# A change to a kernel

A Trainium2 kernel in raw Bass. Each change is traced through the code before it is run; then its result is given, and at the end why.

## The reference

~~~python
import numpy as np
import jax
import jax.numpy as jnp
def _softmax(x, axis=-1):
    return jax.nn.softmax(x, axis=axis)
def _gelu(x):
    return jax.nn.gelu(x, approximate=True)
def _silu(x):
    return jax.nn.silu(x)
def _sigmoid(x):
    return jax.nn.sigmoid(x)
def _layernorm(x, axis=-1, eps=1e-05):
    m = jnp.mean(x, axis=axis, keepdims=True)
    v = jnp.var(x, axis=axis, keepdims=True)
    return (x - m) / jnp.sqrt(v + eps)
def _scatter_add(tgt, idx, src, axis=0):
    return tgt.at[idx].add(src)
def _segment_sum(src, seg, n):
    return jax.ops.segment_sum(src, seg, n)
kernel_name = 'mk_adj_resnorm_d2_adj_r2_f3fcbd'
def setup_inputs(seed: int=0):
    np.random.seed(seed)
    _w = jnp.asarray
    def _rec_inputs():
        import jax
        import jax.numpy as jnp
        _gk = jax.random.key(seed)
        x = 7.22e-05 + 1 * jax.random.normal(jax.random.fold_in(_gk, 1), (16, 512, 128), jnp.float32)
        _a = jax.random.bernoulli(jax.random.fold_in(_gk, 2), 0.03125, (512, 512))
        _a = jnp.logical_or(_a, jnp.swapaxes(_a, -1, -2))
        _a = jnp.logical_or(_a, jnp.eye(512, dtype=bool))
        _af = _a.astype(jnp.float32)
        _af = _af * jax.random.uniform(jax.random.fold_in(_gk, 3), (512, 512), jnp.float32, 0.05, 0.000976562)
        adj = _af
        return (x, adj)
    x, adj = _rec_inputs()
    def _L0_gnn_setup():
        import jax, jax.numpy as jnp
        import numpy as np
        N_STEPS = 8
        SPATIAL_SCALE = 1.0
        key = jax.random.key(seed)
        ks = jax.random.split(key, 6)
        B, N, D = (32, 512, 128)
        x = jax.random.normal(ks[0], (B, N, D), dtype=jnp.float32)
        adj_mx = jax.random.uniform(ks[1], (N, N), dtype=jnp.float32) / N
        alpha_train = jnp.ones((N,), dtype=jnp.float32)
        w = jnp.eye(D, dtype=jnp.float32) + 0.01 * jax.random.normal(ks[2], (D, D), dtype=jnp.float32)
        d = jax.random.uniform(ks[3], (D,), dtype=jnp.float32)
        fc_in_w = jax.random.normal(ks[4], (D, D), dtype=jnp.float32) * (1.0 / np.sqrt(D))
        fc_in_b = jnp.zeros((D,), dtype=jnp.float32)
        return {'x': x, 'adj_mx': adj_mx, 'alpha_train': alpha_train, 'w': w, 'd': d, 'fc_in_w': fc_in_w, 'fc_in_b': fc_in_b, 'vt': 0}
    _L0_gnn_all = _L0_gnn_setup()
    _L0_gnn_in = {k: v for k, v in _L0_gnn_all.items() if k in ('alpha_train', 'w', 'd', 'fc_in_w', 'fc_in_b')}
    del _L0_gnn_all
    def _L1_gnn_setup():
        import jax, jax.numpy as jnp
        import numpy as np
        B, N, D_IN, HID, D_OUT = (64, 512, 128, 128, 128)
        key = jax.random.key(seed)
        kf, ka, kw1, kw2 = jax.random.split(key, 4)
        features = jax.random.normal(kf, (B, N, D_IN), dtype=jnp.float32)
        A = jax.random.uniform(ka, (N, N), dtype=jnp.float32)
        A = 0.5 * (A + A.T)
        lim1 = float(np.sqrt(6.0 / (D_IN + HID)))
        lim2 = float(np.sqrt(6.0 / (HID + D_OUT)))
        W1 = jax.random.uniform(kw1, (D_IN, HID), minval=-lim1, maxval=lim1, dtype=jnp.float32)
        b1 = jnp.zeros((HID,), jnp.float32)
        W2 = jax.random.uniform(kw2, (HID, D_OUT), minval=-lim2, maxval=lim2, dtype=jnp.float32)
        b2 = jnp.zeros((D_OUT,), jnp.float32)
        return {'features': features, 'A': A, 'W1': W1, 'b1': b1, 'W2': W2, 'b2': b2}
    _L1_gnn_all = _L1_gnn_setup()
    _L1_gnn_in = {k: v for k, v in _L1_gnn_all.items() if k in ('W1', 'b1', 'W2', 'b2')}
    del _L1_gnn_all
    return {'x': x, 'adj': adj, 'L0_gnn_alpha_train': _L0_gnn_in['alpha_train'], 'L0_gnn_w': _L0_gnn_in['w'], 'L0_gnn_d': _L0_gnn_in['d'], 'L0_gnn_fc_in_w': _L0_gnn_in['fc_in_w'], 'L0_gnn_fc_in_b': _L0_gnn_in['fc_in_b'], 'L1_gnn_W1': _L1_gnn_in['W1'], 'L1_gnn_b1': _L1_gnn_in['b1'], 'L1_gnn_W2': _L1_gnn_in['W2'], 'L1_gnn_b2': _L1_gnn_in['b2']}
def reference(x, adj, L0_gnn_alpha_train, L0_gnn_w, L0_gnn_d, L0_gnn_fc_in_w, L0_gnn_fc_in_b, L1_gnn_W1, L1_gnn_b1, L1_gnn_W2, L1_gnn_b2):
    import jax
    import jax.numpy as jnp
    def _L0_gnn_ref(x, adj_mx, alpha_train, w, d, fc_in_w, fc_in_b, vt):
        import jax, jax.numpy as jnp
        import numpy as np
        N_STEPS = 8
        SPATIAL_SCALE = 1.0
        x0 = jax.lax.stop_gradient(x)
        h = jnp.einsum('bnd,ed->bne', x, fc_in_w) + fc_in_b
        alph = jax.nn.sigmoid(alpha_train)[:, None]
        d_clamped = jnp.clip(d, 0.0, 1.0)
        w_eff = w * d_clamped @ w.T
        dt = jnp.float32(SPATIAL_SCALE / N_STEPS)
        def euler_step(h, _):
            ax = jnp.einsum('nm,bmd->bnd', adj_mx, h)
            f = alph * 0.5 * (ax - h) + h @ w_eff - h + x0
            return (h + dt * f, None)
        h, _ = jax.lax.scan(euler_step, h, None, length=N_STEPS)
        return h
    def _L1_gnn_ref(features, A, W1, b1, W2, b2):
        import jax, jax.numpy as jnp
        import numpy as np
        B, N, D_IN, HID, D_OUT = (64, 512, 128, 128, 128)
        deg = jnp.sum(A, axis=0) + jnp.sum(A, axis=1) - jnp.diagonal(A)
        d_inv_sqrt = jnp.where(deg > 0, jax.lax.rsqrt(deg), 0.0)
        L = jnp.diag(deg) - A
        L_norm = d_inv_sqrt[:, None] * L * d_inv_sqrt[None, :]
        _, U = jnp.linalg.eigh(L_norm)
        agg = jnp.einsum('mn,bnd->bmd', U.T, features)
        h = jax.nn.relu(agg @ W1 + b1)
        out = h @ W2 + b2
        return jnp.einsum('nm,bmd->bnd', U, out)
    x = _layernorm(x + _L0_gnn_ref(x, adj, L0_gnn_alpha_train, L0_gnn_w, L0_gnn_d, L0_gnn_fc_in_w, L0_gnn_fc_in_b, 0), axis=-1)
    x = _layernorm(x + _L1_gnn_ref(x, adj, L1_gnn_W1, L1_gnn_b1, L1_gnn_W2, L1_gnn_b2), axis=-1)
    return x
_drawn_inputs = setup_inputs
def setup_inputs(seed=0):
    import zlib
    import numpy as np
    out = dict(_drawn_inputs(seed))
    spreads = {'L0_gnn_alpha_train': (1.0, 0.2),
     'L0_gnn_fc_in_b': (0.0, 0.1),
     'L1_gnn_b1': (0.0, 0.1),
     'L1_gnn_b2': (0.0, 0.1)}
    factors = {}
    for name, (base, spread) in spreads.items():
        noise = np.random.default_rng([zlib.crc32(name.encode()), seed]).standard_normal(out[name].shape)
        drawn = base * np.exp(spread * noise) if base else spread * noise
        out[name] = jnp.asarray(drawn.astype(out[name].dtype))
    for name, factor in factors.items():
        out[name] = (out[name] * factor).astype(out[name].dtype)
    return out
~~~

## The kernel

This version passes the check below. Parts that the changes do not touch are left out, as marked.

~~~python
import math
import numpy as np
import concourse.bass as bass
from concourse import mybir
from contextlib import ExitStack
F32 = mybir.dt.float32
ALU = mybir.AluOpType
ACT = mybir.ActivationFunctionType
AX = mybir.AxisListType
P = 128
N = 512
T = N // P
D = 128
B = 16
C = B * D
STEPS = 8
BINOMIAL = [[math.comb(n, i) for i in range(STEPS + 1)] for n in range(STEPS + 1)]
DT = 1.0 / STEPS
LEVELS = [2, 4, 8, 16, 32, 64, 128, 256, 512]
PACKED = [b for b in LEVELS if b < P]
PRODUCTS_FROM = 32
NORMS_FROM = 292
EPS = 2.0 ** -24
LN_EPS = 1e-5
TINY = 1e-34
BIG = 1024.0
CHAIN = 8
PANEL = 16
SPARK = 1e-16
STEP3 = 3
EULER_GROUPS = 127
EULER_UNITS = 551
STREAMS = {4: (2, 3, 5), 3: (2, 2, 4), 2: (0, 0, 1), 1: (0, 0, 0)}
BY_TENSOR = 5
NEWTON = 5
SAFE = 2.0 ** -12
INV = 7
# ... lines 38 to 60 left out
    def __init__(self, eng, sem):
        self.eng, self.sem, self.n = eng, sem, 0
    def __call__(self, ins):
        self.post(ins)
        self.sync()
    def post(self, ins):
        ins.then_inc(self.sem, 1)
        self.n += 1
    def sync(self):
        self.eng.wait_ge(self.sem, self.n)
    def mark(self, ins):
        self.post(ins)
        return self.n
    def wait(self, number):
        self.eng.wait_ge(self.sem, number)
    def restart(self):
        self.sync()
        self.eng.sem_clear(self.sem)
        self.n = 0
def take(eng, sem):
    eng.wait_ge(sem, 1)
    eng.sem_clear(sem)
def wide(ap, n):
    return ap.unsqueeze(2).broadcast_to([ap.shape[0], ap.shape[1], n])
def eig_gnn(nc, x, adj, alpha, w, d, fcw, fcb, W1, b1, W2, b2, consts, out, stop=99):
    ctx = ExitStack()
    with ctx:
        def sb(name, shape):
            return ctx.enter_context(nc.sbuf_tensor(name, shape, F32))
        def sem(name):
            return ctx.enter_context(nc.semaphore(name))
        ps = [ctx.enter_context(nc.psum_tensor(f"ps{i}", [P, N], F32)) for i in range(8)]
        ident = sb("ident", [P, P + 1])
        iota = sb("iota", [P, N])
        G = sb("G", [P, STEPS, P])
# ... lines 96 to 101 left out
        before = sb("before", [P, T, N])
        notafter = sb("notafter", [P, T, N])
        ones = sb("ones", [P, P])
# ... lines 105 to 122 left out
        A = sb("A", [P, T, N])
        AsT = sb("AsT", [P, T, N])
        UR = sb("UR", [P, 2 * T * N])
        U = UR[:, 0:T * N].rearrange("p (t n) -> p t n", t=T)
# ... lines 127 to 129 left out
        m1 = sb("m1", [P, T, N])
# ... lines 131 to 138 left out
        lam = sb("lam", [P, T])
# ... lines 140 to 245 left out
        unit_variances_ready = sem("unit_variances_ready")
        unit_deviations_ready = sem("unit_deviations_ready")
        back_chain = sem("back_chain")
        result_written = sem("result_written")
        couplings_z_ready = sem("couplings_z_ready")
        z_rows_ready = sem("z_rows_ready")
        coupled_rows_ready = sem("coupled_rows_ready")
        permutation_ready = sem("permutation_ready")
        sorted_rows_ready = sem("sorted_rows_ready")
        sorted_vectors_ready = sem("sorted_vectors_ready")
        z_squares_ready = sem("z_squares_ready")
        z_roots_ready = sem("z_roots_ready")
        basis_ready = sem("basis_ready")
# ... lines 259 to 270 left out
        lanes = sb("lanes", [P, 48, T])
        split = ctx.enter_context(nc.sbuf_tensor("split", [P, 4, 2 * T], BF16))
        blocks = sb("blocks", [P, 6, T])
        rows = [hT[:, i * 540:i * 540 + N + 2] for i in range(15)]
        perm16 = h[:, 1, 0:T * N // 2].bitcast(BF16).rearrange("p (t n) -> p t n", t=T)
        inv = h[:, 0, :].rearrange("p (t n) -> p t n", t=T)
# ... lines 277 to 290 left out
        m2w = h[:, 3, :].rearrange("p (t n) -> p t n", t=T)
        U_row = h[:, 2, N:2 * N]
        own_m = h[:, 2, 2 * N:2 * N + 3 * P].rearrange("p (a b) -> p a b", a=3)
        NPART = 3
        m1w = m1[:, :, :].rearrange("p t n -> p (t n)")
        lnr = hT[:, 4 * N:4 * N + 6 * T * B].rearrange("p (q i) -> p q i", q=6)
        GROUPS = B // 4
        lnu = AsT[:, 0, 0:6 * GROUPS * T * 4].rearrange("p (q u b) -> p q u b", q=6, b=4)
        def back_unit(u):
            grp, m = u // T, u % T
            return grp, m, slice(grp * N, (grp + 1) * N)
        def back_units_at(n):
            grp, m = (n - 6) // 4, (n - 6) % 4
            return [grp * T + m] if n >= 6 and grp < GROUPS - 1 else []
# ... lines 305 to 311 left out
        UT = junk_a[:, :]
        feat = [m3[:, 0, :], m3[:, 1, :]]
        hid = [m3[:, 2, :], m3[:, 3, :]]
        def windows(b):
            wl = max(b, P)
            return [(w, wl, range(w // P, (w + wl) // P)) for w in range(0, N, wl)]
        def window(b, j):
            wl = max(b, P)
            w0 = j * P // wl * wl
            return slice(w0, w0 + wl)
        NOTE = small[:, 23:24]
        S0, RN, Q, RQ, HK, RB, SG, GT, GZ, INVB, NINVB, U1, TMP, P0, BETAQ, RB0, HAL = (small[:, i:i + 1] for i in range(17))
        NA, CY = small[:, 44:49], small[:, 50:52]
        XN, N2, AL = (NA[:, i:i + 1] for i in (2, 3, 4))
        corr, y, z, ucN, tcol, y0, acorr, yq = (c4[:, i, :] for i in range(8))
        MB, SPART, MBS = small[:, 32:33], small[:, 33:34], small[:, 34:36]
        scratch = [junk[:, :], eye[:, :, :].rearrange("p a b -> p (a b)"), leafsel[:, :], iota[:, :]]
        panel_rows = [junk_a[0:2 * PANEL, :], qrow[0:2 * PANEL, :]]
        mats = [A, Vt]
        def tiles_on(k):
            return slice((k + 1) // P, T)
        def window_of(k):
            tp = (k + 1) // P
            return tp, T - tp, (k + 1) % P
        def panels():
            for kb in range(PANEL, N - 1, PANEL):
                tp, n_on, pp = window_of(kb)
                if kb + 3 + n_on < N - 1:
                    yield kb, tp, n_on
# ... lines 341 to 345 left out
        def panel_stage(k):
            kb = k - k % PANEL
            if kb in panel_at and k - kb < 3 + panel_at[kb][2]:
                return (kb, k - kb) + panel_at[kb]
            return None
        def column_of(k, tiles, s):
            return pairs[:, tiles, k, s]
# ... lines 353 to 371 left out
        def euler_units(k):
            return units_of[k]
        SCALES_AT = NORMS_FROM + 2 * T * B + 4
        def takes_norm(k):
            return NORMS_FROM <= k <= NORMS_FROM + 2 * T * B or SCALES_AT + 4 <= k < SCALES_AT + 4 + T * B
        def product_by_tensor(k):
            return window_of(k)[1] == 1 or BY_TENSOR <= window_of(k)[1]
# ... lines 379 to 391 left out
        def _(sp):
            sp.dma_start(m1[:, :, :], adj.rearrange("(j p) n -> p j n", p=P)).then_inc(adj_loaded, 16)
            sp.dma_start(ident[:, :], consts["c_ident"]).then_inc(tables_loaded, 16)
            sp.dma_start(lower[:, :], consts["c_lower"]).then_inc(tables_loaded, 16)
# ... lines 396 to 413 left out
            if stop <= 4:
                sp.wait_ge(new_vectors_stored, len(LEVELS))
                return
            for u in range(GROUPS * T):
# ... lines 418 to 423 left out
        def _(pe):
# ... lines 425 to 437 left out
            def spread(bank, column, t=0):
                for j in range(t, T):
                    last = nc.tensor.transpose(bank[:, j * P:(j + 1) * P], column[:, j:j + 1].broadcast_to([P, P]),
                                               ident[:, 0:P])
                return last
            pe.wait_ge(inverse_roots_ready, 1)
            spread(ps[0], c4[:, 10, :]).then_inc(inverse_roots_row_ready, 1)
            def euler():
# ... lines 446 to 466 left out
                nc.tensor.matmul(ps[6 + n % 2][:, tile(0)], wTd[:, :], wT[:, :], start=True, stop=False)
                nc.tensor.matmul(ps[6 + n % 2][:, tile(0)], ident[:, 0:P], cI[:, :], start=False, stop=True).then_inc(euler_ready, 1)
                n += 1
                yield
# ... lines 471 to 570 left out
            def reflected_product(k):
                tp, n_on, pp = window_of(k)
                if n_on >= 2:
                    pe.wait_ge(z_ready, k + 1)
                    nc.tensor.matmul(ps[4][:, 64:65], ones[:, :], SPART, start=True, stop=True).then_inc(s_ready, 1)
                else:
                    pe.wait_ge(zq_ready, k + 1)
                    nc.tensor.matmul(ps[4][:, 64:66], z[:, 0:1].broadcast_to([P, P]), flat[:, tp, 2 * k:2 * k + 4:3],
                                     start=True, stop=True).then_inc(s_ready, 1)
            def keep_clock(halves):
                for _ in range(halves):
                    nc.tensor.matmul(ps[1][:, 0:2 * P].rearrange("p (a d) -> p a d", a=2), ident[:, 0:P],
                                     ident[:, 0:P].unsqueeze(1).broadcast_to([P, 2, P]), start=True, stop=True)
# ... lines 584 to 593 left out
                def pivot_row():
                    if npend:
                        pe.wait_ge(r_ready, k)
                        nc.tensor.matmul(ps[4][:, 0:2 * npend], over(one), flat[:, tp, 2 * first:2 * k],
                                         start=True, stop=True).then_inc(pivot_row_ready, 1)
# ... lines 599 to 739 left out
            def coupling_rows(li):
                b = LEVELS[li]
                pe.wait_ge(couplings_z_ready, li + 1)
                if b < P:
                    nw = T * b
                    nc.tensor.matmul(ps[0][:, 0:nw], own[:, li, :], own_rhs[:, 0:nw], start=True, stop=True)
                    nc.tensor.matmul(ps[1][:, 0:nw], own[:, li, :], own_rhs[:, nw:2 * nw],
                                     start=True, stop=True).then_inc(z_rows_ready, 1)
                else:
                    spread(ps[0], lam)
                    spread(ps[1], lanes[:, 0, :]).then_inc(z_rows_ready, 1)
# ... lines 751 to 852 left out
            def back(u):
                grp, m, cols = back_unit(u)
                pe.wait_ge(mlp_stored, 4 * grp + 4)
                pe.wait_ge(vectors_t_stored, T)
                if u >= 2:
                    pe.wait_ge(back_stored, 4 * (u - 1))
                for j in range(T):
                    last = nc.tensor.matmul(ps[6 + u % 2][:, :], A[:, j, m * P:(m + 1) * P], h[:, j, cols],
                                            start=(j == 0), stop=(j == T - 1))
                last.then_inc(back_ready, 1)
# ... lines 863 to 985 left out
        def _(act):
# ... lines 987 to 1019 left out
            def euler():
# ... lines 1021 to 1030 left out
                nc.scalar.activation(fcwT[:, :], ps[6 + n % 2][:, tile(1)], ACT.Copy)
                nc.scalar.activation(wTd[:, :], ps[6 + n % 2][:, tile(0)], ACT.Copy, scale=dcol[:, 0:1]).then_inc(euler_stored, 1)
                n += 1
                yield
                for i in range(1, STEPS + 1):
                    act.wait_ge(euler_ready, n + 1)
                    nc.scalar.activation(powers[i], ps[6 + n % 2][:, tile(0)], ACT.Copy, scale=DT if i == 1 else 1.0).then_inc(euler_stored, 1)
                    n += 1
                    yield
# ... lines 1040 to 1101 left out
            for k in range(N - 1):
# ... lines 1103 to 1106 left out
                if n_on > 1:
                    act.wait_ge(x_ready, k + 1)
                    nc.scalar.activation(column_of(k, slice(tp + 1, T), 0), column_of(k, slice(tp + 1, T), 1), ACT.Copy)
                    nc.scalar.activation(pairs[:, tp, k, 0:1], pairs[:, tp, k, 1:2], ACT.Copy, scale=below).then_inc(xm_ready, 1)
                for _ in range(euler_units(k - 1)[2] if k else 0):
                    next(state, None)
# ... lines 1113 to 1123 left out
                if final:
                    nc.scalar.activation(pairs[:, tp, N - 1, 0:1], ident[:, 0:1], ACT.Copy, scale=0.0).then_inc(unit_cleared, 1)
                if k and window_of(k - 1)[0] != tp:
                    nc.scalar.activation(pairs[:, tp - 1, k, 0:1], ident[:, 0:1], ACT.Copy, scale=0.0)
                if not final:
                    after = (k + 2) % P
                    if n_on == 1:
                        act.wait_ge(rq_ready, k + 1)
                        act.wait_ge(y_done, k + 1)
                        nc.scalar.activation(yq[:, 0:1], y[:, 0:1], ACT.Copy, scale=RQ).then_inc(yq_ready, 1)
                    if n_on > 1:
                        act.wait_ge(invb_ready, k + 1)
                        nc.scalar.activation(MB, below, ACT.Copy, scale=INVB).then_inc(mb_ready, 1)
                        act.wait_ge(y_done, k + 1)
                        if after:
                            nc.scalar.activation(tcol[:, 1:n_on], y[:, 1:n_on], ACT.Copy, scale=INVB)
                            act.wait_ge(mb_ready, k + 1)
                            nc.scalar.activation(tcol[:, 0:1], y[:, 0:1], ACT.Identity, scale=MB,
                                                 bias=sparks[:, after, 1:2]).then_inc(t_ready, 1)
                        else:
                            if n_on > 2:
                                nc.scalar.activation(tcol[:, 2:n_on], y[:, 2:n_on], ACT.Copy, scale=INVB)
                            nc.scalar.activation(tcol[:, 1:2], y[:, 1:2], ACT.Identity, scale=INVB,
                                                 bias=sparks[:, 0, 1:2]).then_inc(t_ready, 1)
                        act.wait_ge(rq_ready, k + 1)
                        nc.scalar.activation(yq[:, 0:n_on], y[:, 0:n_on], ACT.Copy, scale=RQ).then_inc(yq_ready, 1)
                    act.wait_ge(u1_ready, k + 1)
                    act.wait_ge(ucn_ready, k + 1)
                    nc.scalar.activation(pairs[:, tp, k, 0:1], ident[:, pp:pp + 1], ACT.Identity, scale=U1,
                                         bias=pairs[:, tp, k, 0:1]).then_inc(u_ready, 1)
                for _ in range(euler_units(k)[1]):
                    next(state, None)
# ... lines 1156 to 1172 left out
            def reflector_copies():
                for s in range(INV):
                    act.wait_ge(bw_ready, s + 1)
                    nc.scalar.activation(WX1, ps[5][:, :], ACT.Copy, scale=-1.0)
                    nc.scalar.activation(WX2, ps[6][:, :], ACT.Copy, scale=-1.0).then_inc(bw_stored, 1)
                    yield
                    act.wait_ge(wbw_ready, s + 1)
# ... lines 1180 to 1182 left out
                for grp in range(T):
# ... lines 1184 to 1187 left out
                    act.wait_ge(wuv_ready, grp + 1)
                    nc.scalar.activation(WX2, ps[6][:, :], ACT.Copy, scale=-1.0).then_inc(wuv_stored, 1)
                    yield
                    act.wait_ge(uwuv_ready, grp + 1)
# ... lines 1192 to 1196 left out
            for li, b in enumerate(LEVELS):
                act.wait_ge(z_squares_ready, li + 1)
                used = slice(1, min(T * b, N) + 1)
                nc.scalar.activation(rows[9][:, used], rows[4][:, used], ACT.Sqrt).then_inc(z_roots_ready, 1)
                act.wait_ge(basis_transposed, li + 1)
                for i in range(T):
                    win = window(b, i)
                    last = nc.scalar.activation(m3[:, i, win], ps[i][:, win], ACT.Copy)
                last.then_inc(basis_t_stored, 1)
                for n in range(NEWTON + 1):
                    act.wait_ge(discriminant_ready, li * (NEWTON + 1) + n + 1)
                    nc.scalar.activation(lanes[:, 43, :], lanes[:, 42, :], ACT.Sqrt).then_inc(discriminant_root_ready, 1)
                    if PRODUCTS_FROM <= b < N:
                        next(copies, None)
                act.wait_ge(square_lengths_ready, li + 1)
                nc.scalar.activation(lanes[:, 30, :], lanes[:, 29, :], ACT.Sqrt).then_inc(lengths_ready, 1)
                act.wait_ge(coefficients_transposed, li + 1)
                for i in range(T):
                    win = window(b, i)
# ... lines 1216 to 1226 left out
            def unit_squares(u):
                grp, m, cols = back_unit(u)
                act.wait_ge(means_ready, u + 1)
                for i in range(4):
                    mine = slice(m * C + grp * N + i * D, m * C + grp * N + (i + 1) * D)
                    nc.scalar.activation(m1w[:, m * N + i * D:m * N + (i + 1) * D], hT[:, mine], ACT.Square, bias=lnu[:, 1, u, i:i + 1],
                                         accum_out=lnu[:, 2, u, i:i + 1]).then_inc(unit_squares_ready, 1)
            def unit_deviation(u):
                act.wait_ge(unit_variances_ready, u + 1)
                nc.scalar.activation(lnu[:, 4, u, :], lnu[:, 3, u, :], ACT.Sqrt).then_inc(unit_deviations_ready, 1)
            for n in range(B + 2):
                if n < B:
                    act.wait_ge(hidden_ready, n + 1)
                    if n >= 2:
                        act.wait_ge(mlp_ready, n - 1)
                    nc.scalar.activation(hid[n % 2], ps[2 + n % 2][:, :], ACT.Relu, bias=b1col[:, 0:1]).then_inc(hidden_stored, 1)
                if 2 <= n < 2 + T:
                    i = n - 2
# ... lines 1245 to 1255 left out
        def _(dve):
            c = Chain(dve, prep_chain)
            nc.vector.memset(ones[:, :], 1.0).then_inc(ones_ready, 1)
            dve.wait_ge(adj_loaded, 16)
            dve.wait_ge(tables_loaded, 16 * 2)
# ... lines 1261 to 1271 left out
            c(ts(pos, deg, 0.0, None, ALU.is_gt))
            ts(dmx, deg, TINY, None, ALU.max).then_inc(degrees_ready, 1)
            dve.wait_ge(degree_roots_ready, 1)
            c(nc.vector.reciprocal(dis, dsq))
# ... lines 1276 to 1306 left out
            def sums(out, tiles, n_on, first, npend, bank, space):
                swapped = bank[:, 0:2 * npend].rearrange("p (l s) -> p l s", s=2)[:, :, ::-1]
                if n_on == 1:
                    return h_.mark(stt(out=space[:, 0:2 * npend].rearrange("p (l s) -> p l s", s=2),
                                       in0=pairs[:, T - 1, first:first + npend, :], scalar=1.0, in1=swapped,
                                       op0=ALU.mult, op1=ALU.mult, accum_out=out[:, 0:1])), None
                mine = space[:, 0:n_on * 2 * npend]
                return h_.mark(tt(mine.rearrange("p (t l s) -> p t l s", t=n_on, s=2), pairs[:, tiles, first:first + npend, :],
                                  swapped.unsqueeze(1).broadcast_to([P, n_on, npend, 2]), ALU.mult)), mine
            def reduced(out, products, n_on):
                number, mine = products
                if n_on == 1:
                    return number
                h_.wait(number)
                return h_.mark(nc.vector.tensor_reduce(out[:, 0:n_on], mine.rearrange("p (t l) -> p t l", t=n_on), AX.X, ALU.add))
# ... lines 1322 to 1346 left out
            def householder(k):
# ... lines 1348 to 1420 left out
                if wide_now:
# ... lines 1422 to 1426 left out
                    h_.wait(has_q)
                    nc.vector.reciprocal(RQ, Q).then_inc(rq_ready, 1)
                    has_ninvb = h_.mark(stt(out=NINVB, in0=P0, scalar=-8.0, in1=RB, op0=ALU.mult, op1=ALU.mult))
                    ts(beta, RN, P0, 2.0, ALU.mult, ALU.mult).then_inc(beta_ready, 1)
# ... lines 1431 to 1433 left out
                else:
# ... lines 1435 to 1440 left out
                    h_.wait(has_q)
                    nc.vector.reciprocal(RQ, Q).then_inc(rq_ready, 1)
                    masks = lower[:, pp:pp + 2][:, ::-1]
                    h_.wait(has_ninvb)
# ... lines 1445 to 1491 left out
            h_.sync()
            nc.vector.tensor_copy(NOTE, ones[:, 0:1]).then_inc(diagonal_ready, 1)
            dve.wait_ge(diagonal_row_ready, 1)
            h_(nc.vector.tensor_copy(drow[:, :], ps[0][:, :]))
            nc.vector.tensor_copy(NOTE, ones[:, 0:1]).then_inc(tridiagonal_ready, 1)
            if stop <= 2:
                return
            def magnitude(out, x):
                return nc.vector.scalar_tensor_tensor(out=out, in0=x, scalar=-1.0, in1=x, op0=ALU.mult, op1=ALU.max)
# ... lines 1501 to 1503 left out
            L = lambda i: lanes[:, i, :]
            U32 = mybir.dt.uint32
            def taken_of(dst, rows_, table, scratch):
                g(tt(scratch, rows_, table, ALU.mult))
                g(nc.vector.tensor_reduce(dst, scratch, AX.X, ALU.add))
            def own_value(dst, src):
                for j in range(T):
                    g.post(stt(out=junk[:, j * P:(j + 1) * P], in0=src[:, j * P:(j + 1) * P], scalar=1.0,
                               in1=ident[:, 0:P], op0=ALU.mult, op1=ALU.mult, accum_out=dst[:, j:j + 1]))
                g.sync()
            sg, ae2, u = qrow, am[:, 0:N], U_row
            ORG = small[:, 20:21]
# ... lines 1516 to 1543 left out
            def triangles_begun():
                dve.wait_ge(gram_ready, 1)
                for grp in range(T):
                    g.post(stt(out=junk[:, grp * P:(grp + 1) * P], in0=ps[7][:, grp * P:(grp + 1) * P], scalar=1.0, in1=ident[:, 0:P],
                               op0=ALU.mult, op1=ALU.mult, accum_out=dg4[:, grp:grp + 1]))
                g.post(tt(WN, gram, four(upper[:, :]), ALU.mult))
                g(tt(WNt, gram, four(lower[:, :]), ALU.mult))
            def triangles_finished():
                g(ts(iv4, dg4, 0.0, None, ALU.is_equal))
                g(stt(out=iv4, in0=dg4, scalar=0.5, in1=iv4, op0=ALU.mult, op1=ALU.add))
                g(nc.vector.reciprocal(iv4, iv4))
                for grp in range(T):
                    g.post(ts(WX[:, grp, :], ident[:, 0:P], iv4[:, grp:grp + 1], None, ALU.mult))
                    g.post(ts(WXt[:, grp, :], ident[:, 0:P], iv4[:, grp:grp + 1], None, ALU.mult))
                g.sync()
                nc.vector.tensor_copy(small[:, 63:64], ones[:, 0:1]).then_inc(triangles_ready, 1)
            four = lambda m: m.unsqueeze(1).broadcast_to([P, T, P])
            gram = ps[7][:, :].rearrange("p (a b) -> p a b", a=T)
            dg4, iv4 = L(46), L(47)
            dve.wait_ge(iota_loaded, 16)
            def couplings_out(li):
                b = LEVELS[li]
                if b < P:
                    nw, z4 = T * b, L(0)
                    lanes_of = lambda i: own_rhs[:, i * nw:(i + 1) * nw].rearrange("p (t c) -> p t c", t=T)
                    table = sel[li].unsqueeze(1).broadcast_to([P, T, b])
                    g.post(tt(lanes_of(0), table, wide(lam[:, :], b), ALU.mult))
                    g(tt(lanes_of(1), table, wide(z4, b), ALU.mult))
                nc.vector.tensor_copy(small[:, 62:63], ones[:, 0:1]).then_inc(couplings_z_ready, 1)
            def spread_out(matrix, lanes_in):
                b = lanes_in.shape[2]
                shape = [P, T, P // b, b]
                li = LEVELS.index(b)
                g(tt(matrix[:, 0:T * P].rearrange("p (t q c) -> p t q c", t=T, c=b), lanes_in.unsqueeze(2).broadcast_to(shape),
                     own[:, li, :].rearrange("p (q c) -> p q c", c=b).unsqueeze(1).broadcast_to(shape), ALU.mult))
            CHANGED = small[:, 28:29]
            changed = dve.alloc_register("changed")
            for li, b in enumerate(LEVELS):
# ... lines 1582 to 1592 left out
                if li == 0:
                    g(nc.vector.tensor_copy(z4, couplings4[:, 0, :]))
                    couplings_out(0)
                    triangles_begun()
                g(nc.vector.memset(edges[:, :, nw + 1:nw + 2], 0.0))
                g.post(nc.vector.memset(rows[7][:, nw + 1:nw + 2], 1.0))
                rho4 = L(11)
                if packed:
                    cuts = ae2[:, cut].rearrange("p (t q) -> p t q", t=T)
                    picked_cuts = junk[:, 0:N // b].rearrange("p (t q) -> p t q", t=T)
                    g(tt(picked_cuts, cuts, own[:, li, 0:P:b].unsqueeze(1).broadcast_to([P, T, P // b]), ALU.mult))
                    g(nc.vector.tensor_reduce(rho4, picked_cuts, AX.X, ALU.add))
                dve.wait_ge(z_rows_ready, li + 1)
# ... lines 1606 to 1659 left out
                if packed:
# ... lines 1661 to 1665 left out
                    g(tt(each(parts16[:, 2 * NPART * nw:(2 * NPART + 1) * nw]), perm, wide(split[:, 3, 0:T], b), ALU.mult))
                nc.vector.tensor_copy(NOTE, ones[:, 0:1]).then_inc(permutation_ready, 1)
                if li == 0:
                    triangles_finished()
# ... lines 1670 to 1684 left out
                def close_pairs(which, d_before, z_before):
                    g.post(tt(t1, ds, d_before, ALU.subtract))
                    g(tt(t2, z2, z_before, ALU.add))
                    g.post(tt(t1, t1, t1, ALU.mult))
                    g(tt(t2, t2, t2, ALU.mult))
                    g.post(tt(t1, t1, z2, ALU.mult))
                    g(tt(each(t2), each(t2), wide(tol2, b), ALU.mult))
                    g(tt(t1, t1, z_before, ALU.mult))
                    g(tt(t1, t1, t2, ALU.is_le))
                    g(tt(which, t1, pv, ALU.mult))
                def rotate_pairs():
                    g.post(nc.vector.tensor_tensor_scan(zz, fl, z2, 0.0, ALU.mult, ALU.add))
                    g(nc.vector.tensor_tensor_scan(w, fl, zd, 0.0, ALU.mult, ALU.add))
                    g(nc.vector.reciprocal(rz, zz))
                    g(tt(t1, w, rz, ALU.mult))
                    g(tt(t1, t1, ds, ALU.subtract))
                    g(tt(t1, t1, fl, ALU.mult))
                    g(tt(dp, t1, ds, ALU.add))
                    close_pairs(newfl, before_of(12), before_of(4))
                    g(tt(t1, newfl, fl, ALU.not_equal))
                    g(nc.vector.tensor_reduce(CHANGED, t1, AX.X, ALU.max))
# ... lines 1706 to 1709 left out
                with dve.If_ne(changed, 0):
                    with dve.Fori(0, CHAIN):
                        g(nc.vector.tensor_copy(fl, newfl))
                        rotate_pairs()
                        g.restart()
                nc.vector.tensor_copy(NOTE, ones[:, 0:1]).then_inc(z_squares_ready, 1)
                dve.wait_ge(z_roots_ready, li + 1)
                zsig, nss = row(5), row(8)
# ... lines 1718 to 1738 left out
                else:
                    for r in range(T):
# ... lines 1741 to 1746 left out
                        g(tt(m2[:, r, most], m2[:, r, most], prod[:, most], ALU.subtract))
                nc.vector.tensor_copy(NOTE, ones[:, 0:1]).then_inc(basis_ready, 1)
                dall = row(12)
                g.post(tt(t1, after_of(7), after_of(7), ALU.mult))
# ... lines 1751 to 1795 left out
                g(tt(g4, g4, nlast, ALU.mult))
                g.post(ts(nact, act4, -1.0, 1.0, ALU.mult, ALU.add))
                g(tt(x1, x1, last4, ALU.mult))
                g(tt(g4, g4, x1, ALU.add))
                g(tt(g4, g4, act4, ALU.mult))
                g(tt(g4, g4, nact, ALU.add))
                g(ts(h4, g4, 0.5, None, ALU.mult))
                wl = b
                Dm = each(flat_of(A[:, :, :])[:, 0:nw]) if packed else A[:, :, 0:b]
                Rm = each(flat_of(inv)[:, 0:nw]) if packed else inv[:, :, 0:b]
                weighted = [each(flat_of(m2w)[:, i * nw:(i + 1) * nw]) for i in range(3)] if packed else []
                all_weighted = flat_of(m2w)[:, 0:3 * nw].rearrange("p (q t) -> p q t", t=b) if packed else None
                def shifted(origin):
                    g(stt(out=far, in0=nact, scalar=-BIG / 3, in1=origin, op0=ALU.mult, op1=ALU.add))
                    if packed:
                        g(tt(Dm, each(dall), wide(far, b), ALU.subtract))
                        g(tt(Dm, Dm, each(pen), ALU.add))
                        return
                    for j in range(T):
                        win = window(b, j)
                        g.post(stt(out=Dm[:, j, :], in0=dall[:, win], scalar=far[:, j:j + 1], in1=pen[:, win],
                                   op0=ALU.subtract, op1=ALU.add))
                    g.sync()
                def secular(at, left, right_gap, keep_bounds):
                    g(tt(Rm, Dm, wide(at, wl), ALU.subtract))
                    g(nc.vector.reciprocal(Rm, Rm))
                    if packed:
                        g(tt(weighted[0], Rm, each(t2), ALU.mult))
                        g(tt(weighted[1], weighted[0], Rm, ALU.mult))
                        g.post(nc.vector.tensor_reduce(lanes[:, 37:39, :].rearrange("p a t -> p (a t)"), all_weighted[:, 0:2 * T, :],
                                                       AX.X, ALU.add))
                    else:
                        for j in range(T):
                            g.post(stt(out=m2w[:, j, 0:wl], in0=Rm[:, j, :], scalar=rho4[:, j:j + 1], in1=zf2[:, window(b, j)],
                                       op0=ALU.mult, op1=ALU.mult, accum_out=sum1[:, j:j + 1]))
                    has_sum1 = g.n
                    g.post(tt(bb, at, way, ALU.mult))
                    if left is not None:
                        g.post(tt(a_, at, left, ALU.add))
                    to_left = at if left is None else a_
                    has_ends = g.n
                    g.wait(has_sum1)
                    if packed:
                        g.post(tt(weighted[2], weighted[1], Rm, ALU.mult))
                    else:
                        for j in range(T):
                            g.post(stt(out=m1[:, j, 0:wl], in0=Rm[:, j, :], scalar=1.0, in1=m2w[:, j, 0:wl],
                                       op0=ALU.mult, op1=ALU.mult, accum_out=sum2[:, j:j + 1]))
                    has_sum2 = g.n
                    g.wait(has_ends)
                    has_side = g.mark(ts(neg, sum1, -1.0, None, ALU.is_lt))
                    g.post(ts(npos, sum1, -1.0, None, ALU.is_ge))
                    g.post(tt(bb, right_gap, bb, ALU.subtract))
                    has_left = g.mark(tt(x2, to_left, way, ALU.mult))
                    g.wait(has_sum2)
                    if packed:
                        g.post(nc.vector.tensor_reduce(sum3, weighted[2], AX.X, ALU.add))
                    else:
                        for j in range(T):
                            g.post(stt(out=m1[:, j, 0:wl], in0=Rm[:, j, :], scalar=1.0, in1=m1[:, j, 0:wl],
                                       op0=ALU.mult, op1=ALU.mult, accum_out=sum3[:, j:j + 1]))
                    has_sum3 = g.n
                    g.wait(has_left)
                    g.post(tt(H, to_left, bb, ALU.mult))
                    has_distances = g.mark(tt(x2, bb, x2, ALU.subtract))
                    g.wait(has_side)
# ... lines 1862 to 1879 left out
                    g(tt(x1, x1, x2, ALU.add))
                    ts(disc, x1, 0.0, None, ALU.max).then_inc(discriminant_ready, 1)
                def moved(at, roots):
                    dve.wait_ge(discriminant_root_ready, roots)
                    g(tt(x1, slp, root, ALU.add))
                    g(ts(x1, x1, TINY, None, ALU.max))
                    g(nc.vector.reciprocal(x1, x1))
                    g(tt(x1, val, x1, ALU.mult))
                    g(stt(out=x1, in0=x1, scalar=-2.0, in1=at, op0=ALU.mult, op1=ALU.add))
                roots_so_far = li * (NEWTON + 1)
                shifted(d4)
                secular(h4, None, g4, False)
                g(tt(side, nlast, act4, ALU.mult))
                g(tt(right, neg, side, ALU.mult))
                g.post(ts(nright, right, -1.0, 1.0, ALU.mult, ALU.add))
                g(tt(neg, neg, right, ALU.subtract))
                g.post(tt(org4, right, nxt4, ALU.mult))
                g(tt(side, nright, d4, ALU.mult))
# ... lines 1898 to 1903 left out
                g.post(stt(out=cut_l, in0=h4, scalar=SAFE, in1=lo, op0=ALU.mult, op1=ALU.add))
                g(stt(out=cut_h, in0=h4, scalar=-SAFE, in1=hi, op0=ALU.mult, op1=ALU.add))
                shifted(org4)
                moved(h4, roots_so_far + 1)
                g(tt(x1, x1, gR, ALU.subtract))
                g(tt(x1, x1, cut_h, ALU.min))
                g(tt(t4, x1, cut_l, ALU.max))
                for n in range(NEWTON):
                    secular(t4, gR, gL, True)
                    g(tt(q16, hi, lo, ALU.subtract))
                    g.post(stt(out=neg, in0=q16, scalar=SAFE, in1=neg, op0=ALU.mult, op1=ALU.mult))
                    g(stt(out=npos, in0=q16, scalar=SAFE, in1=npos, op0=ALU.mult, op1=ALU.mult))
                    g.post(tt(cut_h, hi, neg, ALU.subtract))
                    g.post(tt(cut_l, lo, npos, ALU.add))
                    moved(t4, roots_so_far + n + 2)
                    g(tt(x1, x1, cut_h, ALU.min))
                    g(tt(t4, x1, cut_l, ALU.max))
                g(tt(x1, t4, act4, ALU.mult))
                g(tt(lam[:, :], org4, x1, ALU.add))
                g(tt(Rm, Dm, wide(x1, wl), ALU.subtract))
                g(nc.vector.reciprocal(Rm, Rm))
                vectors = weighted[0] if packed else None
                if packed:
                    g(tt(vectors, Rm, each(zsig), ALU.mult))
                    g(tt(weighted[1], vectors, vectors, ALU.mult))
                    g.post(nc.vector.tensor_reduce(sum1, weighted[1], AX.X, ALU.add))
                else:
                    for j in range(T):
                        win = window(b, j)
                        g(tt(m1[:, j, win], Rm[:, j, :], zsig[:, win], ALU.mult))
                        g.post(stt(out=m2w[:, j, 0:wl], in0=m1[:, j, win], scalar=1.0, in1=m1[:, j, win],
                                   op0=ALU.mult, op1=ALU.mult, accum_out=sum1[:, j:j + 1]))
                g.sync()
                ts(L(29), sum1, TINY, None, ALU.max).then_inc(square_lengths_ready, 1)
                dve.wait_ge(lengths_ready, li + 1)
                g(nc.vector.reciprocal(sum2, L(30)))
# ... lines 1940 to 1963 left out
                if packed:
                    spread_out(flat_of(m1[:, :, :]), vectors)
                nc.vector.tensor_copy(NOTE, ones[:, 0:1]).then_inc(coefficients_ready, 1)
            if stop <= 4:
                return
            def back_sums(u):
                grp, m, cols = back_unit(u)
                dve.wait_ge(back_ready, u + 1)
                for i in range(4):
                    mine = slice(grp * N + i * D, grp * N + (i + 1) * D)
                    stt(out=hT[:, m * C + mine.start:m * C + mine.stop], in0=ps[6 + u % 2][:, i * D:(i + 1) * D], scalar=1.0,
                        in1=xs[:, m, mine], op0=ALU.mult, op1=ALU.add, accum_out=lnu[:, 0, u, i:i + 1]).then_inc(back_stored, 1)
                dve.wait_ge(back_stored, 4 * (u + 1))
                ts(lnu[:, 1, u, :], lnu[:, 0, u, :], -1.0 / D, None, ALU.mult).then_inc(means_ready, 1)
            def unit_variance(u):
                dve.wait_ge(unit_squares_ready, 4 * (u + 1))
                ts(lnu[:, 3, u, :], lnu[:, 2, u, :], 1.0 / D, LN_EPS, ALU.mult, ALU.add).then_inc(unit_variances_ready, 1)
            dve.wait_ge(x_normalised, T * B)
            w_ = Chain(dve, back_chain)
            def unit_result(u):
                grp, m, cols = back_unit(u)
                dve.wait_ge(unit_deviations_ready, u + 1)
                dve.wait_ge(means_ready, u + 1)
                w_(nc.vector.reciprocal(lnu[:, 5, u, :], lnu[:, 4, u, :]))
                for i in range(4):
                    mine = slice(grp * N + i * D, grp * N + (i + 1) * D)
                    ts(xs[:, m, mine], hT[:, m * C + mine.start:m * C + mine.stop], lnu[:, 1, u, i:i + 1], lnu[:, 5, u, i:i + 1],
                       ALU.add, ALU.mult).then_inc(result_ready, 1)
            def back_step(u):
                back_sums(u)
                if u >= 1:
                    unit_variance(u - 1)
                if u >= 2:
                    unit_result(u - 2)
# ... lines 1998 to 2015 left out
_INS = ["x", "adj", "L0_gnn_alpha_train", "L0_gnn_w", "L0_gnn_d", "L0_gnn_fc_in_w", "L0_gnn_fc_in_b",
        "L1_gnn_W1", "L1_gnn_b1", "L1_gnn_W2", "L1_gnn_b2"]
STOP = 99
def kernel(**inputs):
# ... lines 2020 to 2023 left out
    for name in _INS:
        a = np.ascontiguousarray(inputs[name])
        arrays[f"in_{name}"] = a
        args.append(nc.dram_tensor(f"in_{name}", a.shape, mybir.dt.from_np(a.dtype), kind="ExternalInput").ap())
    for name, table in shape_constants().items():
        a = np.ascontiguousarray(table, dtype=np.float32)
        arrays[name] = a
        consts[name] = nc.dram_tensor(name, a.shape, F32, kind="ExternalInput").ap()
    out = nc.dram_tensor("out_0", (B, N, D), F32, kind="ExternalOutput").ap()
# ... lines 2033 to 2036 left out
~~~

## The check

Each version is built for the chip and then run in the instruction-level simulator with its race detector on. The run must end, and the outputs must be finite and agree with the reference within bounds. A version can fail by a data race, a semaphore race, a deadlock, NaN or inf, wrong values, a read of memory that it has not written, or a refusal by the build. The simulator fills memory that was never written with NaN and refuses most reads of bytes that still belong to an earlier tile.

## Change 1, to the kernel above

~~~diff
--- before.py
+++ after.py
@@ -249,6 +249,8 @@
         result_written = sem("result_written")
         couplings_z_ready = sem("couplings_z_ready")
         z_rows_ready = sem("z_rows_ready")
+        points_ready = sem("points_ready")
+        differences_ready = sem("differences_ready")
         coupled_rows_ready = sem("coupled_rows_ready")
         permutation_ready = sem("permutation_ready")
         sorted_rows_ready = sem("sorted_rows_ready")
@@ -320,6 +322,8 @@
             w0 = j * P // wl * wl
             return slice(w0, w0 + wl)
         NOTE = small[:, 23:24]
+        shared_from = sum(b < P for b in LEVELS)
+        points_before = lambda li: (li - shared_from) * (NEWTON + 2)
         S0, RN, Q, RQ, HK, RB, SG, GT, GZ, INVB, NINVB, U1, TMP, P0, BETAQ, RB0, HAL = (small[:, i:i + 1] for i in range(17))
         NA, CY = small[:, 44:49], small[:, 50:52]
         XN, N2, AL = (NA[:, i:i + 1] for i in (2, 3, 4))
@@ -1203,9 +1207,18 @@
                     win = window(b, i)
                     last = nc.scalar.activation(m3[:, i, win], ps[i][:, win], ACT.Copy)
                 last.then_inc(basis_t_stored, 1)
+                def differences(n, at):
+                    act.wait_ge(points_ready, points_before(li) + n + 1)
+                    for j in range(T):
+                        nc.scalar.activation(inv[:, j, 0:b], A[:, j, 0:b], ACT.Identity, scale=-1.0,
+                                             bias=at[:, j:j + 1]).then_inc(differences_ready, 1)
+                if b >= P:
+                    differences(0, lanes[:, 17, :])
                 for n in range(NEWTON + 1):
                     act.wait_ge(discriminant_ready, li * (NEWTON + 1) + n + 1)
                     nc.scalar.activation(lanes[:, 43, :], lanes[:, 42, :], ACT.Sqrt).then_inc(discriminant_root_ready, 1)
+                    if b >= P:
+                        differences(n + 1, lanes[:, 19, :] if n < NEWTON else lanes[:, 33, :])
                     if PRODUCTS_FROM <= b < N:
                         next(copies, None)
                 act.wait_ge(square_lengths_ready, li + 1)
@@ -1596,7 +1609,7 @@
                     triangles_begun()
                 g(nc.vector.memset(edges[:, :, nw + 1:nw + 2], 0.0))
                 g.post(nc.vector.memset(rows[7][:, nw + 1:nw + 2], 1.0))
-                rho4 = L(11)
+                rho4, nrho4 = L(11), blocks[:, 5, :]
                 if packed:
                     cuts = ae2[:, cut].rearrange("p (t q) -> p t q", t=T)
                     picked_cuts = junk[:, 0:N // b].rearrange("p (t q) -> p t q", t=T)
@@ -1799,6 +1812,8 @@
                 g(tt(g4, g4, x1, ALU.add))
                 g(tt(g4, g4, act4, ALU.mult))
                 g(tt(g4, g4, nact, ALU.add))
+                if not packed:
+                    g.post(ts(nrho4, rho4, -1.0, None, ALU.mult))
                 g(ts(h4, g4, 0.5, None, ALU.mult))
                 wl = b
                 Dm = each(flat_of(A[:, :, :])[:, 0:nw]) if packed else A[:, :, 0:b]
@@ -1816,9 +1831,17 @@
                         g.post(stt(out=Dm[:, j, :], in0=dall[:, win], scalar=far[:, j:j + 1], in1=pen[:, win],
                                    op0=ALU.subtract, op1=ALU.add))
                     g.sync()
-                def secular(at, left, right_gap, keep_bounds):
-                    g(tt(Rm, Dm, wide(at, wl), ALU.subtract))
-                    g(nc.vector.reciprocal(Rm, Rm))
+                def reciprocals(n):
+                    for j in range(T):
+                        dve.wait_ge(differences_ready, T * (points_before(li) + n) + j + 1)
+                        g.post(nc.vector.reciprocal(Rm[:, j, :], Rm[:, j, :]))
+                def secular(n, at, left, right_gap, keep_bounds):
+                    if packed:
+                        g(tt(Rm, Dm, wide(at, wl), ALU.subtract))
+                        g(nc.vector.reciprocal(Rm, Rm))
+                    else:
+                        reciprocals(n)
+                        g.sync()
                     if packed:
                         g(tt(weighted[0], Rm, each(t2), ALU.mult))
                         g(tt(weighted[1], weighted[0], Rm, ALU.mult))
@@ -1826,7 +1849,7 @@
                                                        AX.X, ALU.add))
                     else:
                         for j in range(T):
-                            g.post(stt(out=m2w[:, j, 0:wl], in0=Rm[:, j, :], scalar=rho4[:, j:j + 1], in1=zf2[:, window(b, j)],
+                            g.post(stt(out=m2w[:, j, 0:wl], in0=Rm[:, j, :], scalar=nrho4[:, j:j + 1], in1=zf2[:, window(b, j)],
                                        op0=ALU.mult, op1=ALU.mult, accum_out=sum1[:, j:j + 1]))
                     has_sum1 = g.n
                     g.post(tt(bb, at, way, ALU.mult))
@@ -1839,7 +1862,7 @@
                         g.post(tt(weighted[2], weighted[1], Rm, ALU.mult))
                     else:
                         for j in range(T):
-                            g.post(stt(out=m1[:, j, 0:wl], in0=Rm[:, j, :], scalar=1.0, in1=m2w[:, j, 0:wl],
+                            g.post(stt(out=m1[:, j, 0:wl], in0=Rm[:, j, :], scalar=-1.0, in1=m2w[:, j, 0:wl],
                                        op0=ALU.mult, op1=ALU.mult, accum_out=sum2[:, j:j + 1]))
                     has_sum2 = g.n
                     g.wait(has_ends)
@@ -1852,7 +1875,7 @@
                         g.post(nc.vector.tensor_reduce(sum3, weighted[2], AX.X, ALU.add))
                     else:
                         for j in range(T):
-                            g.post(stt(out=m1[:, j, 0:wl], in0=Rm[:, j, :], scalar=1.0, in1=m1[:, j, 0:wl],
+                            g.post(stt(out=m1[:, j, 0:wl], in0=Rm[:, j, :], scalar=-1.0, in1=m1[:, j, 0:wl],
                                        op0=ALU.mult, op1=ALU.mult, accum_out=sum3[:, j:j + 1]))
                     has_sum3 = g.n
                     g.wait(has_left)
@@ -1886,9 +1909,17 @@
                     g(nc.vector.reciprocal(x1, x1))
                     g(tt(x1, val, x1, ALU.mult))
                     g(stt(out=x1, in0=x1, scalar=-2.0, in1=at, op0=ALU.mult, op1=ALU.add))
+                def moved_to(n):
+                    if packed or n == NEWTON:
+                        g(tt(t4, x1, cut_l, ALU.max))
+                    else:
+                        tt(t4, x1, cut_l, ALU.max).then_inc(points_ready, 1)
+                        dve.wait_ge(points_ready, points_before(li) + n + 2)
                 roots_so_far = li * (NEWTON + 1)
                 shifted(d4)
-                secular(h4, None, g4, False)
+                if not packed:
+                    nc.vector.tensor_copy(NOTE, ones[:, 0:1]).then_inc(points_ready, 1)
+                secular(0, h4, None, g4, False)
                 g(tt(side, nlast, act4, ALU.mult))
                 g(tt(right, neg, side, ALU.mult))
                 g.post(ts(nright, right, -1.0, 1.0, ALU.mult, ALU.add))
@@ -1907,9 +1938,9 @@
                 moved(h4, roots_so_far + 1)
                 g(tt(x1, x1, gR, ALU.subtract))
                 g(tt(x1, x1, cut_h, ALU.min))
-                g(tt(t4, x1, cut_l, ALU.max))
+                moved_to(0)
                 for n in range(NEWTON):
-                    secular(t4, gR, gL, True)
+                    secular(n + 1, t4, gR, gL, True)
                     g(tt(q16, hi, lo, ALU.subtract))
                     g.post(stt(out=neg, in0=q16, scalar=SAFE, in1=neg, op0=ALU.mult, op1=ALU.mult))
                     g(stt(out=npos, in0=q16, scalar=SAFE, in1=npos, op0=ALU.mult, op1=ALU.mult))
@@ -1917,11 +1948,18 @@
                     g.post(tt(cut_l, lo, npos, ALU.add))
                     moved(t4, roots_so_far + n + 2)
                     g(tt(x1, x1, cut_h, ALU.min))
-                    g(tt(t4, x1, cut_l, ALU.max))
-                g(tt(x1, t4, act4, ALU.mult))
-                g(tt(lam[:, :], org4, x1, ALU.add))
-                g(tt(Rm, Dm, wide(x1, wl), ALU.subtract))
-                g(nc.vector.reciprocal(Rm, Rm))
+                    moved_to(n + 1)
+                if packed:
+                    g(tt(x1, t4, act4, ALU.mult))
+                    g.post(tt(lam[:, :], org4, x1, ALU.add))
+                    g(tt(Rm, Dm, wide(x1, wl), ALU.subtract))
+                    g(nc.vector.reciprocal(Rm, Rm))
+                else:
+                    tt(x1, t4, act4, ALU.mult).then_inc(points_ready, 1)
+                    dve.wait_ge(points_ready, points_before(li) + NEWTON + 2)
+                    g.post(tt(lam[:, :], org4, x1, ALU.add))
+                    reciprocals(NEWTON + 1)
+                    g.sync()
                 vectors = weighted[0] if packed else None
                 if packed:
                     g(tt(vectors, Rm, each(zsig), ALU.mult))
@@ -1930,7 +1968,7 @@
                 else:
                     for j in range(T):
                         win = window(b, j)
-                        g(tt(m1[:, j, win], Rm[:, j, :], zsig[:, win], ALU.mult))
+                        g(stt(out=m1[:, j, win], in0=Rm[:, j, :], scalar=-1.0, in1=zsig[:, win], op0=ALU.mult, op1=ALU.mult))
                         g.post(stt(out=m2w[:, j, 0:wl], in0=m1[:, j, win], scalar=1.0, in1=m1[:, j, win],
                                    op0=ALU.mult, op1=ALU.mult, accum_out=sum1[:, j:j + 1]))
                 g.sync()
~~~

### Trace

1. The hunks in order.
 - New semaphores `points_ready` and `differences_ready`.
 - `shared_from`, and `points_before` with stride `NEWTON + 2`.
 - ScalarE: `differences(n, at)` reads `A` and a column group of `lanes`, and writes `inv`. It is called once before the root loop and once per root, when `b >= P`.
 - VectorE: `nrho4 = blocks[:, 5, :]`, written for unpacked levels.
 - `reciprocals(n)` and a new first argument for `secular`.
 - Three scalars change sign.
 - `moved_to`, a first-point increment on a `NOTE` copy, a last point on `x1`, `lam` posted, and the vector product negated.

2. Point counts. `PACKED` is 2 to 64, so `shared_from` is 6, and levels 128, 256 and 512 have bases 0, 7 and 14. For level 128 VectorE raises `points_ready` with the `NOTE` copy (1) and `moved_to(0)` (2). `moved_to(1)` to `moved_to(4)` give 3 to 6, `moved_to(5)` takes the `g` branch, and `x1` gives 7. ScalarE waits for 1 in `differences(0, ...)`, then `n + 2` for n = 0..5, which is 2 to 7. Level 256 begins at 8 and level 512 ends at 21. Producer and consumer agree.

3. Difference counts. Each call posts four increments. `reciprocals(n)` waits for `T * (points_before(li) + n) + j + 1`: 1..4 for n = 0, 13..16 for n = 3, 25..28 for n = 6, and 29 first at the next level. Calls are n = 0, 1..5 and `NEWTON + 1` = 6, seven in all. Could different increments meet one wait? Only ScalarE raises it and only VectorE raises the other. The Trainium skill's PSUM page calls both queues strict FIFO, and the existing `g.wait(has_sum1)` needs the same in-order counting. No mismatch.

4. Can the two engines wait on each other? ScalarE does root n, then blocks in `differences(n + 1, ...)`. VectorE reaches that point after `moved(...)`, whose only wait shown is `discriminant_root_ready`, already raised by that Sqrt. VectorE then waits for the differences before producing the next discriminant, for which ScalarE waits afterwards. For n = 5 the point is `x1`, before `square_lengths_ready`. `differences(0, ...)` follows the basis copies, and VectorE raises the first point after `shifted(d4)` without needing a later ScalarE result on any printed line. `next(copies, None)` keeps its place between root n and root n + 1, behind a point that needs nothing from the copies. No cycle appears; the bodies of the copies and products are partly left out.

5. Are the ScalarE reads of `A` ordered after `shifted`? Its last line is `g.sync()`, followed by the `NOTE` copy that raises point 1. The second `shifted(org4)` overwrites `A` after `secular(0, ...)` has waited for all four differences, so ScalarE has finished reading, and its own sync precedes point 2. `Dm[:, j, :]` covers `A[:, j, 0:b]`, exactly what ScalarE reads. At the next level `A` is rewritten after the 28th difference. Both directions hold.

6. Does a ScalarE write to `inv` overtake a VectorE read? `secular` reads `Rm` in the sum1, sum2 and sum3 passes. Its late `g(tt(x1, x1, x2, ALU.add))` waits for every post so far, sum3 included, before `discriminant_ready`; the next point comes later still. After the final reciprocals, `g.sync()` and the `g(stt(...))` products finish before the next level's first point. A packed level's last use of `inv` is likewise behind `g`. The earlier data of `h[:, 0, :]` was overwritten by VectorE in the old version, and ScalarE now comes after a VectorE point, so it inherits that order. Ordered everywhere shown.

7. The bias columns. ScalarE uses `lanes` 17, 19 and 33 for `h4`, `t4` and `x1`; the assignments of these names are in left-out lines, so the match is not established here. On ordering: `h4` is completed by `g(ts(h4, ...))`; `t4` and `x1` raise the point themselves. VectorE rewrites `t4` or `x1` only after waiting for all the differences. The `lam` post only reads `x1`, concurrently with ScalarE, and the closing `g.sync()` collects it.

8. The `NOTE` copy. Could it be an unordered second write to that column after the `basis_ready` copy? Many `g` operations issued after that copy are waited for first, the `g.sync()` in `shifted` being the last. With FIFO completion on VectorE, the old write has landed. `coefficients_ready` later writes `NOTE` after ScalarE replied to the point. Closed.

9. Signs. The activation yields `at - Dm`, so the reciprocal is the negative of the old R. With `nrho4`, `m2w` is (-R)(-rho)z, the old value. sum2 multiplies -R by -1 and by `m2w`; sum3 does the same with `m1`. The vector product uses -1 and `zsig`. All four values are the old ones. Every unpacked use of `Rm` printed is converted; the left-out part of `secular` cannot be inspected. The ScalarE page gives func(scale·in + bias) as one fused multiply-add with single rounding, so the difference does not lose accuracy.

10. `nrho4`. The write is posted just before `g(ts(h4, ...))`, whose wait covers it, and is first read in sum1. Row 5 lies inside `blocks` of six rows; other users are in left-out lines. `rho4` itself is unchanged.

11. Operands. `A`, `inv` and the bias are fp32 SBUF; ScalarE may read and write them, and a `[P, 1]` bias is legal with Identity, as the passing `tcol` line uses. `inv[:, j, 0:b]` is fully written before its reciprocal. Packed levels keep both former instructions, and `lam` posted there is collected by the next `g`.

12. Weighing. No fault follows from a printed line. The riskiest new access is ScalarE overwriting `inv` while VectorE could still read it for sum3; `g(tt(x1, x1, x2, ALU.add))` ahead of the discriminant closes it. Among what remains open are the lane numbers and row 5 of `blocks`. The forecast is that the version builds, ends and agrees with the reference.

Verdict before the run: it passes the check (chance of passing: 82 in 100).

### Result

The version passed the check. It also gave the right result on a Trainium2 chip.

## Why change 1 passed

A near version gave wrong values:

~~~text
output 0 (16, 512, 128): relative error 7.646e-01 (under 2e-2 is asked for); farthest at (8, 40, 55): 2.110090970993042 for -2.614027976989746
~~~

From that version to this one:

~~~diff
--- before.py
+++ after.py
@@ -1969,5 +1969,5 @@
                     for j in range(T):
                         win = window(b, j)
-                        g(tt(m1[:, j, win], Rm[:, j, :], zsig[:, win], ALU.mult))
+                        g(stt(out=m1[:, j, win], in0=Rm[:, j, :], scalar=-1.0, in1=zsig[:, win], op0=ALU.mult, op1=ALU.mult))
                         g.post(stt(out=m2w[:, j, 0:wl], in0=m1[:, j, win], scalar=1.0, in1=m1[:, j, win],
                                    op0=ALU.mult, op1=ALU.mult, accum_out=sum1[:, j:j + 1]))
~~~

The change holds because every unpacked use of `Rm` absorbs a flipped sign. ScalarE now writes `inv` as `at - Dm`, where VectorE had computed `Dm - at`, so `Rm` holds the negated reciprocal. Four uses correct it: `nrho4` in the sum1 pass, `scalar=-1.0` in the sum2 and sum3 passes, and `scalar=-1.0` in the product with `zsig`.

The last is the easiest to miss, since it lies outside `secular`. The near version kept `tt(m1[:, j, win], Rm[:, j, :], zsig[:, win], ALU.mult)`, which gives `m1` the wrong sign for levels 128, 256 and 512. The squares in `sum1` hide this, so lengths stay right and everything remains finite. The message gives relative error 7.646e-01. Negating an eigenvector does not cancel between U and its transpose here, because `jax.nn.relu(agg @ W1 + b1)` stands between the two products in the reference, and the kernel has `ACT.Relu` with `bias=b1col[:, 0:1]`. The lines that carry `m1` on to the eigenvectors are left out.

The rule comes from the code: a reversed difference must be undone at each odd use. Ordering also holds: ScalarE rewrites `inv` only after a `points_ready` increment that follows waits for VectorE's reads.

The trace in hindsight. The forecast was right. Step 9 decided it: it followed the reversed difference through all four uses, the one the near version lacked included. Steps 2 and 3 recount correctly: seven points per level, bases 0, 7 and 14, last point 21, and 28 differences per level. Step 7 left the lane numbers 17, 19 and 33 to unprinted assignments, step 10 left the other users of row 5 of `blocks`, step 9 the unseen part of `secular`, and step 4 the copies and products; the pass shows no fault there under the check.

To carry over. When a change moves a subtraction to another engine with its operands reversed, follow the sign to every use of the result, including those outside the edited helper and those whose squares hide it.
